# A change to a kernel

A Trainium2 kernel in raw Bass. Each change is traced through the code before it is run; then its result is given, and at the end why.

## The inputs

The reference program's inputs, by name, type and shape:

~~~text
x: float32 [8, 128, 256]
ctx_2048: float32 [8, 128, 256]
g_xattn: float32 [2]
g_ffn: float32 [2]
L0_xattn_ssm_kernel: float32 [16, 256]
L0_xattn_D: float32 [16]
L0_ffn_base_W: float32 [256, 256]
L0_ffn_router_W: float32 [32, 256]
L0_ffn_A: float32 [64, 256]
L0_ffn_B: float32 [256, 64]
L0_ffn_biases: float32 [64]
L1_xattn_wq: float32 [256, 256]
L1_xattn_bq: float32 [256]
L1_xattn_wkv: float32 [512, 256]
L1_xattn_bkv: float32 [512]
L1_xattn_wp: float32 [256, 256]
L1_xattn_bp: float32 [256]
L1_ffn_gate: float32 [8, 256]
L1_ffn_expert_bias: float32 [8]
L1_ffn_w1: float32 [8, 128, 256]
L1_ffn_w2: float32 [8, 256, 128]
L1_ffn_w3: float32 [8, 128, 256]
L1_ffn_shared_w1: float32 [128, 256]
L1_ffn_shared_w2: float32 [256, 128]
L1_ffn_shared_w3: float32 [128, 256]
~~~

## The kernel

This version passes the check below. Parts that the changes do not touch are left out, as marked.

~~~python
from contextlib import ExitStack
import concourse.bass as bass
from concourse import mybir
F32 = mybir.dt.float32
BF16 = mybir.dt.bfloat16
ALU = mybir.AluOpType
ACT = mybir.ActivationFunctionType
AX = mybir.AxisListType
P = 128
VW = 32
NB = 8
DM = 256
NH0, HD0 = 16, 8
NL = DM // P
NH1, HD1 = 16, 16
NR, RP, TOPK = 64, 2, 8
NE, HID = 8, 128
GT = 4
NG = NB // GT
EPS = 1e-5
QMAX = 127.0
SMIN = 1e-8
LORA = TOPK * 16.0 / TOPK
ROUND = 1.5 * 2.0 ** 23
GONE = -3.0e38
FULL = 3.0e38
NS = 14
RING = 6
XS = 4
D_AT, BIAS_AT = 0, NH0
BV_AT = BIAS_AT + NR
BP_AT = BV_AT + DM
EB_AT = BP_AT + DM
G_AT = EB_AT + NE
ROWS = G_AT + 4
class Steps:
    def __init__(self, eng, sem):
        self.eng, self.sem, self.n = eng, sem, 0
    def mark(self, ins):
        ins.then_inc(self.sem, 1)
        self.n += 1
    def wait(self):
        self.eng.wait_ge(self.sem, self.n)
def build(nc, x, ctxr, kern, consts, rows, cols, wff, bt, wkv, wqp, gate, w1, w3, w2, sw1, sw3, sw2, out):
    with ExitStack() as ctx:
        def sb(name, shape, dt=F32):
            return ctx.enter_context(nc.sbuf_tensor(name, shape, dt))
        def sem(name):
            return ctx.enter_context(nc.semaphore(name))
        PS = ctx.enter_context(nc.psum_tensor("PS", [P, 8, 512], F32))
        X = sb("X", [P, NB, DM])
        CT = sb("CT", [P, NL, NB, P])
        T_R = sb("T_R", [P, NH0 * 2 * P])
# ... lines 54 to 56 left out
        WST = sb("WST", [P, 2, 2048])
        QT = sb("QT", [P, NL, NB, P])
        CON = sb("CON", [P, 2 * P + 2])
        ROW = sb("ROW", [P, ROWS])
        COL = sb("COL", [P, 4])
        WFF = sb("WFF", [P, NL, 352])
        BT = sb("BT", [NR, DM])
        WKV = sb("WKV", [P, NL, 2 * DM])
        WQP = sb("WQP", [P, 4, DM])
        IDB = sb("IDB", [P, P], BF16)
        KP = sb("KP", [NH0, 384])
        lagged = nc.dram_tensor("lagged", [NH0, 384], F32).ap()
        TG = sb("TG", [P, 4])
        NMR = sb("NMR", [P, NB])
        MV = sb("MV", [P, NB, 2])
        ST6 = sb("ST6", [P, NB, 6])
        RS = sb("RS", [P, NB])
        LNV = sb("LNV", [P, NB])
        EPSC = sb("EPSC", [P, 1])
        WS = sb("WS", [P, 4])
        WR = sb("WR", [P, 4])
        SWPB = sb("SWPB", [P, DM])
        BPG = sb("BPG", [P, DM])
        ONES = sb("ONES", [P, P])
        SM = sb("SM", [P, 512])
        I = CON[:, 0:P]
        T = T_R[:, :].rearrange("p (h c) -> p h c", h=NH0)
        J = CON[:, P:2 * P]
        KV = R1[:, 0:RING * 1024].rearrange("p (s c n) -> p s c n", s=RING, c=NL * NB)
        PR = R2[:, :].rearrange("p (c i h j) -> p c i h j", c=NL * NB, i=8, h=NH0)
        MASK = CON[:, 2 * P:2 * P + 2]
        def carve(region, at=0):
            at = [at]
            def take(n, dt=F32):
                a = at[0]
                words = n if dt is F32 else n // 2
                at[0] += words
                v = region[:, a:a + words]
                return v if dt is F32 else v.bitcast(dt)
            return take
        t = carve(T_R)
        FZ = t(2 * DM).rearrange("p (a d) -> p a d", a=2)
        FZT = t(2 * DM).rearrange("p (a k n) -> p a k n", a=2, k=NL)
        FE = t(2 * 32).rearrange("p (a n) -> p a n", a=2)
        FE1 = t(2 * 32).rearrange("p (a n) -> p a n", a=2)
        FS = t(2 * 32).rearrange("p (a n) -> p a n", a=2)
        FL = t(2 * NR).rearrange("p (a n) -> p a n", a=2)
        FR = t(2 * NR).rearrange("p (a n) -> p a n", a=2)
        FSP = t(2 * NR).rearrange("p (a n) -> p a n", a=2)
        FM8 = t(2 * 8).rearrange("p (a n) -> p a n", a=2)
        FSUM = t(2)
        FRS = t(2)
        FMG = t(2 * NR).rearrange("p (a n) -> p a n", a=2)
        FMT = t(2 * P).rearrange("p (a n) -> p a n", a=2)
        t = carve(R1)
        KT = t(NB * 2 * P).rearrange("p (c b m) -> p c b m", b=NB, c=2)
        V = t(NB * NH1 * VW).rearrange("p (b h d) -> p b h d", b=NB, h=NH1)
# ... lines 114 to 119 left out
        GW = t(NL * NE).rearrange("p (k n) -> p k n", k=NL)
        HST = t(512)
        XPB = t(NB * DM).rearrange("p (b d) -> p b d", b=NB)
        Z0 = XPB
        t = carve(R3)
        WQI = t(4 * DM, BF16).rearrange("p (w k n) -> p w k n", w=2, k=NL)
        WQT = t(4 * DM).rearrange("p (a n) -> p a n", a=4)
        WQB = t(4 * DM, BF16).rearrange("p (a n) -> p a n", a=4)
        DG = t(2 * P).rearrange("p (a n) -> p a n", a=2)
        t = carve(R2)
        AZ = t(2 * DM).rearrange("p (a d) -> p a d", a=2)
        AT_ = t(2 * DM).rearrange("p (a d) -> p a d", a=2)
        AQ = t(2 * DM, BF16).rearrange("p (a d) -> p a d", a=2)
        AQT = t(2 * DM, BF16).rearrange("p (a k n) -> p a k n", a=2, k=NL)
        AQH = t(2 * DM).rearrange("p (a c n) -> p a c n", a=2, c=2)
        O = t(2 * DM).rearrange("p (a d) -> p a d", a=2)
        OT_ = t(2 * DM).rearrange("p (a d) -> p a d", a=2)
        OQ = t(2 * DM, BF16).rearrange("p (a d) -> p a d", a=2)
        OQT = t(2 * DM, BF16).rearrange("p (a k n) -> p a k n", a=2, k=NL)
        KBD = t(2 * 4 * P).rearrange("p (a c s m) -> p a c s m", a=2, c=2, s=2)
        SS = t(2 * 16 * P).rearrange("p (a k m) -> p a k m", a=2, k=16)
        ET = t(2 * 16 * P).rearrange("p (a k n) -> p a k n", a=2, k=16)
# ... lines 142 to 144 left out
        Y = t(2 * DM).rearrange("p (a d) -> p a d", a=2)
        OTS = t(2 * 512).rearrange("p (a n) -> p a n", a=2)
        t = carve(R2)
        MX = QT[:, :, :, :].rearrange("p a b n -> p (a b n)").rearrange("p (b d) -> p b d", b=NB)
        s_at = carve(SS[:, :, :, :].rearrange("p a k m -> p (a k m)"))
        XB = s_at(XS * GT * DM, BF16).rearrange("p (a b d) -> p a b d", a=XS, b=GT)
        XBT = s_at(XS * NL * 512, BF16).rearrange("p (a j k n) -> p a j k n", a=XS, j=GT, k=NL)
        t2 = carve(CT[:, :, :, :].rearrange("p a b n -> p (a b n)"))
        MZT = t2(NG * NL * 512).rearrange("p (g k n) -> p g k n", g=NG, k=NL)
        HS = t(2 * 512).rearrange("p (a n) -> p a n", a=2)
        HT = t(2 * 512, BF16).rearrange("p (a n) -> p a n", a=2)
        AM, AS, AR = SM[:, 0:8], SM[:, 8:16], SM[:, 16:24]
        OM, OS, OR = SM[:, 24:32], SM[:, 32:40], SM[:, 40:48]
        MX1 = SM[:, 48:48 + 32].rearrange("p (a k) -> p a k", a=2)
        RO = SM[:, 80:80 + 32].rearrange("p (a k) -> p a k", a=2)
        take = carve(SM, 112)
        GE, GE1, GS, GM = (take(GT * NE).rearrange("p (b n) -> p b n", b=GT) for _ in range(4))
        GR, GL = (take(GT * NS).rearrange("p (b n) -> p b n", b=GT) for _ in range(2))
        GG = take(NB * NE).rearrange("p (b n) -> p b n", b=NB)
        L = {n: sem("ld_" + n) for n in ("x0", "x1", "kern", "lag", "g", "ctx", "k0", "k1", "k2", "k3", "con", "row", "col", "wff", "bt", "wkv",
# ... lines 165 to 198 left out
        f_ex, f_rt, f_mt, f_me, f_lo, x2 = (sem(n) for n in (
# ... lines 200 to 204 left out
            "x2"))
        ones_s = sem("ones_s")
        v_ones = sem("v_ones")
        v_b = sem("v_b")
# ... lines 209 to 214 left out
            "a_zq"))
        a_tr, a_zt, a_mm, a_q0, a_qt, a_q = (sem(n) for n in (
            "a_tr",
            "a_zt",
            "a_mm",
            "a_q0",
            "a_qt",
            "a_q"))
        a_s0 = sem("a_s0")
        a_s, a_mx, a_sub, a_et, a_ex, a_pv = (sem(n) for n in (
            "a_s",
            "a_mx",
            "a_sub",
            "a_et",
            "a_ex",
            "a_pv"))
        o_pe, o_nt = sem("o_pe"), sem("o_nt")
        o_n, o_q, o_tr, o_ev, o_mm, o_y, x3 = (sem(n) for n in (
            "o_n",
# ... lines 234 to 240 left out
        y_d, x3_d = sem("y_d"), sem("x3_d")
        m_ln, m_rs, m_z, m_tr, m_zt, m_gl, m_ge, m_gt = (sem(n) for n in (
            "m_ln",
            "m_rs",
            "m_z",
            "m_tr",
            "m_zt",
            "m_gl",
            "m_ge",
            "m_gt"))
        e_xb, e_h, e_si, e_ht, e_acc = (sem(n) for n in (
            "e_xb",
            "e_h",
            "e_si",
            "e_ht",
            "e_acc"))
        e_xa, e_xd = sem("e_xa"), sem("e_xd")
        e_td = [sem("e_td%d" % n) for n in range(XS)]
        x4, stored = sem("x4"), sem("stored")
        last_si, last_ht, last_acc = sem("last_si"), sem("last_ht"), sem("last_acc")
        PREP = 15
        FOLD0 = 2
        FRT = 8
        AZT = 5
        ONT = 6
        LATE = 3
        MGT = 2 * GT + 4
        block = ctx.enter_context(nc.Block())
        AB = NL * NB
        CTH = CT[:, :, :, :].rearrange("p a b n -> p (a b) n")
        QTH = QT[:, :, :, :].rearrange("p a b n -> p (a b) n")
        def dve_has(h):
            return h % 4 == 0
        def upper(eng, h):
            k = CTH[:, :, HD0 * h:HD0 * h + HD0]
            return eng.tensor_tensor(KV[:, h % RING, :, 0:32].rearrange("p c (i j) -> p c i j", i=4),
                                     k[:, :, 0:4].unsqueeze(3).to_broadcast([P, AB, 4, 8]),
                                     k.unsqueeze(2).to_broadcast([P, AB, 4, 8]), ALU.mult)
        def lower(eng, h):
            k = CTH[:, :, HD0 * h + 4:HD0 * h + 8]
            return eng.tensor_tensor(KV[:, h % RING, :, 32:48].rearrange("p c (i j) -> p c i j", i=4),
                                     k.unsqueeze(3).to_broadcast([P, AB, 4, 4]),
                                     k.unsqueeze(2).to_broadcast([P, AB, 4, 4]), ALU.mult)
        def f_bank(b):
            return 5 if b == NB - 1 else 2 + b % 2
        def a_bank(b):
            return 4 if b < 2 else 6
        def o_bank(b):
            return 6 if b < NB - LATE else (b - NB + LATE) % 2
        def acc(g, j):
            return PS[:, ((0, 1), (6, 0))[g][j // 2], DM * (j % 2):DM * (j % 2) + DM]
        GE_AT = 3
        TC = [0, 2, 4, 10, NH0]
        PLAIN = 2
        UNITS = NG * (NE + 1)
        HALF = DM
        def gates_done(g):
            return MGT * (g + 1) - g
        def expert(v):
            return v - v // (NE + 1) - 1
        def unit(u):
            return u + 1 + u // NE
        @block.sync
        def _(sp):
            def lags(n, src):
                lo, hi = TC[n], TC[n + 1]
                sp.dma_start(T[:, lo:hi, :], bass.AP(src.tensor, lo * 384, [[1, P], [384, hi - lo], [1, 2 * P]])
                             ).then_inc(L["k%d" % n], 16)
            def rows_in(n):
                sp.dma_start(X[:, GT * n:GT * n + GT, :], x[:, GT * n:GT * n + GT, :]).then_inc(L["x%d" % n], 16)
            rows_in(0)
            sp.dma_start(CT[:, :, :, :], ctxr).then_inc(L["ctx"], 16)
            rows_in(1)
            lags(0, kern)
            sp.dma_start(WKV[:, :, :], wkv).then_inc(L["wkv"], 16)
            sp.wait_ge(L["lag"], 16)
            lags(1, lagged)
            lags(2, lagged)
            lags(3, lagged)
            sp.dma_start(WFF[:, :, :], wff).then_inc(L["wff"], 16)
            sp.dma_start(BT[:, :], bt).then_inc(L["bt"], 16)
            sp.dma_start(WST[:, 0, :].rearrange("p (k e n) -> p k e n", k=NL, e=NE), w1).then_inc(L["w1"], 16)
            sp.dma_start(WST[:, 1, :].rearrange("p (k e n) -> p k e n", k=NL, e=NE), w3).then_inc(L["w3"], 16)
            sp.wait_ge(wcast, 1)
            sp.dma_start(WST[:, 0, :].rearrange("p (e n) -> p e n", e=NE), w2).then_inc(L["w2"], 16)
            for name, dst, src in (("gate", GW, gate), ("sw1", SW1, sw1), ("sw3", SW3, sw3)):
                sp.dma_start(dst, src).then_inc(L[name], 16)
            sp.dma_start(SW2, sw2).then_inc(L["sw2"], 16)
            def store(b):
                sp.wait_ge(x4, b + 1)
                sp.dma_start(out[b], X[:, b, :]).then_inc(stored, 16)
            for u in range(NG * NE):
                if u == 0:
                    sp.wait_ge(a_et, 4 * NB)
                sp.wait_ge(e_xb, 2 * (u + 1))
                sp.wait_ge(e_xa, u + 1)
                sp.wait_ge(e_xd, u + 1)
                if u >= XS:
                    sp.wait_ge(e_h, 2 * (unit(u - XS) + 1))
                sp.dma_start(XBT[:, u % XS].rearrange("p j k n -> p (j k) n"),
                             XB[:, u % XS].rearrange("p j d -> p (j d)"), transpose=True).then_inc(e_td[u % XS], 16)
                if u >= NG * NE - GT:
                    store(u - (NG * NE - GT))
            for b in range(GT, NB):
                store(b)
            sp.wait_ge(stored, 16 * NB)
        @block.gpsimd
        def _(pool):
            nc.gpsimd.memset(ONES[:, :], 1.0).then_inc(ones_s, 1)
            nc.gpsimd.memset(EPSC[:, :], EPS).then_inc(ones_s, 1)
            nc.gpsimd.memset(GL[:, :, :], FULL).then_inc(ones_s, 1)
            pool.wait_ge(L["kern"], 16)
            nc.gpsimd.tensor_tensor(KP[:, P - 1:P], KP[:, P - 1:P], KP[:, 383:384], ALU.add).then_inc(lag0, 1)
            pool.wait_ge(L["ctx"], 16)
            for h in range(NH0):
                if not dve_has(h):
                    if h >= RING:
                        pool.wait_ge(conv, h - RING + 1)
                    if h == 3:
                        pool.wait_ge(nmr, 2)
                    upper(nc.gpsimd, h).then_inc(kv_p, 1)
                    lower(nc.gpsimd, h).then_inc(kv_p, 1)
            pool.wait_ge(conv, NH0)
            nc.gpsimd.memset(V[:, :, :, 16:17], 1.0).then_inc(v_ones, 1)
            nc.gpsimd.memset(V[:, :, :, 17:VW], 0.0).then_inc(v_ones, 1)
            def bias_values(b):
                pool.wait_ge(vev, b + 1)
                v = V[:, b, :, 0:HD1]
                nc.gpsimd.tensor_tensor(v, v, ROW[:, BV_AT:BV_AT + DM].rearrange("p (h d) -> p h d", h=NH1), ALU.add
                                        ).then_inc(v_b, 1)
            def block_keys(b):
                if b == 0:
                    pool.wait_ge(kev, 2)
                if b == GT:
                    pool.wait_ge(kev, 2 * NG)
                if b == 2:
                    pool.wait_ge(a_s0, 2)
                elif b > 2:
                    pool.wait_ge(a_s, b - 2)
                for c in range(2):
                    nc.gpsimd.tensor_tensor(KBD[:, b % 2, c], KT[:, c, b, :].unsqueeze(1).to_broadcast([P, 2, P]),
                                            MASK.unsqueeze(2).to_broadcast([P, 2, P]), ALU.mult).then_inc(kbd, 1)
            def bias_rows(b):
                pool.wait_ge(x2, b + 1)
                nc.gpsimd.tensor_tensor(XPB[:, b, :], X[:, b, :], BPG[:, :], ALU.add).then_inc(xpb, 1)
            def finish(b):
                pool.wait_ge(o_y, b + 1)
                nc.gpsimd.tensor_tensor(Y[:, b % 2, :], Y[:, b % 2, :], SWPB[:, :], ALU.mult).then_inc(o_sc, 1)
                pool.wait_ge(o_sc, b + 1)
                nc.gpsimd.tensor_tensor(X[:, b, :], Y[:, b % 2, :], XPB[:, b, :], ALU.add).then_inc(x3, 1)
            def expert_rows(u):
                g, e = divmod(u, NE)
                pool.wait_ge(m_gt, gates_done(g))
                if u == 0:
                    pool.wait_ge(a_et, 4 * NB)
                if u >= XS:
                    pool.wait_ge(e_td[u % XS], 16 * (u // XS))
                for j in range(2):
                    b = GT * g + j
                    nc.gpsimd.tensor_scalar(XB[:, u % XS, j, :], MX[:, b, :], GG[:, b, e:e + 1], 1.0,
                                            ALU.mult, ALU.mult).then_inc(e_xb, 1)
            def fold_sums(b):
                pool.wait_ge(prod, 3 * NH0)
                pair = PR[:, :, :, :, :].rearrange("p (a b) i h j -> p b a (i h j)", a=NL)[:, b]
                nc.gpsimd.tensor_tensor(pair[:, :, 0:512], pair[:, :, 0:512], pair[:, :, 512:1024], ALU.add
                                        ).then_inc(fold, 1)
            fold_sums(FOLD0)
            bias_values(0)
            fold_sums(FOLD0 + 1)
            for b in range(1, NB - 2):
                bias_values(b)
                if b + FOLD0 + 1 < NB:
                    fold_sums(b + FOLD0 + 1)
            pool.wait_ge(prep, PREP)
            pool.wait_ge(isum, NB)
            block_keys(0)
            bias_values(NB - 2)
            bias_values(NB - 1)
            block_keys(1)
            for b in range(NB - 2):
                bias_rows(b)
            pool.wait_ge(v_dg, 3)
            for b in range(2, NB):
                block_keys(b)
                if b < 4:
                    bias_rows(b + NB - 4)
                if b >= 5:
                    finish(b - 5)
            for b in range(NB - 5, NB - LATE):
                finish(b)
            expert_rows(0)
            expert_rows(1)
            for u in range(2, NG * NE):
                expert_rows(u)
        @block.scalar
        def _(act):
            act.dma_start(KP[:, :], kern).then_inc(L["kern"], 16)
            act.dma_start(CON[:, :], consts).then_inc(L["con"], 16)
            act.dma_start(ROW[:, :], rows.to_broadcast([P, ROWS])).then_inc(L["row"], 16)
            nc.scalar.preload_act_table_set("natural_log_exp_and_others")
            act.wait_ge(lag0, 1)
            act.dma_start(lagged, KP[:, :]).then_inc(L["lag"], 16)
            act.wait_ge(ones_s, 2)
            def rstd(sem_in, count, lo, hi, done, base):
                act.wait_ge(sem_in, count)
                nc.scalar.activation(LNV[:, lo:hi], MV[:, lo:hi, 1:2].rearrange("p a b -> p (a b)"), ACT.Ln,
                                     bias=EPSC[:, 0:1]).then_inc(done, 1)
                act.wait_ge(done, base + 1)
                nc.scalar.activation(RS[:, lo:hi], LNV[:, lo:hi], ACT.Exp, scale=-0.5).then_inc(done, 1)
            for n in range(2):
                rstd(ln0, NB * (n + 1), GT * n, GT * n + GT, rstd0, 2 * n)
                if n == 1:
# ... lines 453 to 455 left out
                for b in range(GT * n, GT * n + GT):
                    nc.scalar.activation(Z0[:, b, :], X[:, b, :], ACT.Identity, bias=NMR[:, b:b + 1],
                                         scale=RS[:, b:b + 1]).then_inc(z0, 1)
            act.dma_start(COL[:, :], cols).then_inc(L["col"], 16)
            act.dma_start(WQP[:, :, :], wqp).then_inc(L["wqp"], 16)
# ... lines 461 to 465 left out
            for c in range(4):
                act.wait_ge(prep, 3 + 3 * (c + 1))
                nc.scalar.activation(WQB[:, c, :], WQT[:, c, :], ACT.Copy, bias=-ROUND).then_inc(wq_b, 1)
            act.wait_ge(wtr, 1)
            nc.scalar.copy(WQI[:, :, :, :], PS[:, 6, :].bitcast(BF16).rearrange("p (w k n) -> p w k n", w=2, k=NL)
                           ).then_inc(wev, 1)
            def keys_out(u):
                g, c = divmod(u, 2)
                act.wait_ge(ktr, u + 1)
                nc.scalar.activation(KT[:, c, GT * g:GT * g + GT, :],
                                     PS[:, 4, :].rearrange("p (b m) -> p b m", b=GT),
                                     ACT.Identity, bias=COL[:, 2 + c:3 + c]).then_inc(kev, 1)
            def values_out(b):
                if b == 0:
                    act.wait_ge(v_ones, 2)
                act.wait_ge(vtr, b + 1)
                nc.scalar.copy(V[:, b, :, 0:HD1], PS[:, 5, 0:DM].rearrange("p (h d) -> p h d", h=NH1)
                               ).then_inc(vev, 1)
            def f_rstd(b):
                rstd(f_ln, 2 * (b + 1), b, b + 1, f_rs, 2 * b)
            def f_evac(b):
                act.wait_ge(f_tr, b + 1)
                nc.scalar.copy(FZT[:, b % 2, :, :],
                               PS[:, f_bank(b), 0:DM].rearrange("p (k n) -> p k n", k=NL)
                               ).then_inc(f_zt, 1)
            def f_exp(b):
                act.wait_ge(f_mm, b + 1)
                nc.scalar.activation(FE[:, b % 2, :], PS[:, 6 + b % 2, 0:32], ACT.Exp, scale=-1.0
                                     ).then_inc(f_ex, 1)
            def f_mev(b):
                act.wait_ge(f_mt, b + 1)
                nc.scalar.activation(FMT[0:NR, b % 2, :], PS[0:NR, f_bank(b), 0:P], ACT.Copy, scale=LORA
                                     ).then_inc(f_me, 1)
            def a_rstd(b):
                rstd(a_ln, 2 * (b + 1), b, b + 1, a_rs, 2 * b)
            def a_zq_(b):
                act.wait_ge(a_z, AZT * (b + 1))
                nc.scalar.activation(AQ[:, b % 2, :], AT_[:, b % 2, :], ACT.Copy, bias=-ROUND).then_inc(a_zq, 1)
            def a_zt_(b):
                act.wait_ge(a_tr, b + 1)
                nc.scalar.copy(AQT[:, b % 2, :, :],
                               PS[:, a_bank(b), 0:P].bitcast(BF16).rearrange("p (k n) -> p k n", k=NL)
                               ).then_inc(a_zt, 1)
            def a_q0_(b):
                act.wait_ge(a_mm, b + 1)
                nc.scalar.activation(Q0[:, b % 2, :], PS[:, a_bank(b), P:P + DM], ACT.Copy, scale=AS[:, b:b + 1]
                                     ).then_inc(a_q0, 1)
            def a_q_(b):
                act.wait_ge(a_qt, b + 1)
                for c in range(2):
                    nc.scalar.activation(AQH[:, b % 2, c, :], PS[:, a_bank(b), P * c:P * c + P], ACT.Identity,
                                         bias=COL[:, c:c + 1], scale=WS[:, c:c + 1]).then_inc(a_q, 1)
            def a_exp(b, k):
                act.wait_ge(a_et, 4 * b + k + 1)
                nc.scalar.activation(ET[:, b % 2, 4 * k:4 * k + 4, :],
                                     PS[:, 4 + k % 2, :].rearrange("p (h n) -> p h n", h=4), ACT.Exp
                                     ).then_inc(a_ex, 1)
            def o_pe_(b):
                act.wait_ge(a_pv, b + 1)
                nc.scalar.copy(OTS[:, b % 2, :], PS[:, 7, :]).then_inc(o_pe, 1)
            def o_q_(b):
                act.wait_ge(o_n, ONT * (b + 1))
                nc.scalar.activation(OQ[:, b % 2, :], OT_[:, b % 2, :], ACT.Copy, bias=-ROUND).then_inc(o_q, 1)
            def o_y_(b):
                act.wait_ge(o_mm, b + 1)
                if 2 <= b < NB - 1:
                    act.wait_ge(x3, b - 1)
                elif b == NB - 1:
                    act.wait_ge(x3_d, 1)
                nc.scalar.activation(Y[:, b % 2, :], PS[:, o_bank(b), P:P + DM], ACT.Copy, scale=OS[:, b:b + 1]
                                     ).then_inc(o_y, 1)
            def o_ev_(b):
                act.wait_ge(o_tr, b + 1)
                nc.scalar.copy(OQT[:, b % 2, :, :],
                               PS[:, o_bank(b), 0:P].bitcast(BF16).rearrange("p (k n) -> p k n", k=NL)
                               ).then_inc(o_ev, 1)
            def m_rstd(b):
                rstd(m_ln, 2 * (b + 1), b, b + 1, m_rs, 2 * b)
            def m_zt_(b):
                act.wait_ge(m_tr, b + 1)
                nc.scalar.copy(MZT[:, b // GT, :, P * (b % GT):P * (b % GT) + P],
                               PS[:, 6, 0:DM].rearrange("p (k n) -> p k n", k=NL)).then_inc(m_zt, 1)
            def m_ge_(g):
                act.wait_ge(m_gl, g + 1)
                if g >= 1:
                    act.wait_ge(m_gt, gates_done(g - 1))
                logits = PS[:, 6, 0:GT * NE].rearrange("p (b n) -> p b n", b=GT)
                if g == 0:
                    nc.scalar.activation(GE[:, :, :], logits, ACT.Exp, scale=-1.0).then_inc(m_ge, 1)
                else:
                    nc.scalar.activation(GE[:, :, :], logits, ACT.Tanh, scale=0.5).then_inc(m_ge, 1)
# ... lines 557 to 582 left out
            for s in range(NB):
# ... lines 584 to 586 left out
                    a_exp(s - 1, 0)
                if s >= 5:
                    m_rstd(s - 5)
                if s >= 3:
                    o_q_(s - 3)
                if s + 2 < NB:
                    a_q0_(s + 2)
                if s >= 1:
                    a_exp(s - 1, 1)
                if s + 2 < NB:
                    a_q_(s + 2)
                if 1 <= s < NB - 3:
                    a_rstd(s + 3)
                if s >= 1:
                    a_exp(s - 1, 2)
                    a_exp(s - 1, 3)
                if s >= 3:
                    o_ev_(s - 3)
                if s + 3 < NB:
# ... lines 606 to 612 left out
            def last_rows(u):
                g, e = divmod(u, NE)
                b = GT * g + GT - 1
                act.wait_ge(m_gt, gates_done(g))
                if u == 0:
                    act.wait_ge(a_et, 4 * NB)
                if u >= XS:
                    act.wait_ge(e_td[u % XS], 16 * (u // XS))
                nc.scalar.activation(XB[:, u % XS, GT - 1, :], MX[:, b, :], ACT.Copy, scale=GG[:, b, e:e + 1]
                                     ).then_inc(e_xa, 1)
            def silu(v):
                act.wait_ge(e_h, 2 * v + 1)
                if v >= 2:
                    act.wait_ge(e_ht, v - 1)
                nc.scalar.activation(HS[:, v % 2, :], PS[:, 2 + 2 * (v % 2), :], ACT.Silu).then_inc(e_si, 1)
# ... lines 628 to 670 left out
        def _(dve):
            V_ = nc.vector
            st = Steps(dve, ln0)
            def head_products(h):
                if h >= RING:
                    dve.wait_ge(conv, h - RING + 1)
                upper(V_, h).then_inc(kv_d, 1)
                lower(V_, h).then_inc(kv_d, 1)
            def toeplitz(h):
                if h in TC:
                    dve.wait_ge(L["k%d" % TC.index(h)], 16)
                V_.scalar_tensor_tensor(T[:, h, 0:P], J, ROW[:, D_AT + h:D_AT + h + 1], T[:, h, 0:P],
                                        ALU.mult, ALU.add).then_inc(toep, 1)
            def q_out(b):
                dve.wait_ge(qtr, b + 1)
                V_.tensor_scalar(QT[:, :, b, :], PS[:, 4 + b % 4, 0:DM].rearrange("p (a n) -> p a n", a=NL),
                                 TG[:, 0:1], None, ALU.mult).then_inc(qt, 1)
            def units_of(h):
                if h == 0:
# ... lines 690 to 692 left out
                C = PS[:, at:at + 2, :].rearrange("p a (b c) -> p (a b) c", b=NB)
                q = QTH[:, :, HD0 * h:HD0 * h + HD0]
                CU = C[:, :, 0:32].rearrange("p c (i j) -> p c i j", i=4)
# ... lines 696 to 702 left out
            def stats(n):
                dve.wait_ge(L["x%d" % n], 16)
                for b in range(GT * n, GT * n + GT):
                    st.mark(V_.bn_stats(ST6[:, b, :], X[:, b, :]))
                st.wait()
                for b in range(GT * n, GT * n + GT):
                    st.mark(V_.bn_aggr(MV[:, b, :], ST6[:, b, :]))
            def shifts(n):
                dve.wait_ge(rstd0, 2 * n + 2)
                half = slice(GT * n, GT * n + GT)
                V_.scalar_tensor_tensor(NMR[:, half], MV[:, half, 0:1].rearrange("p a b -> p (a b)"), -1.0,
                                        RS[:, half], ALU.mult, ALU.mult).then_inc(nmr, 1)
            stats(0)
            shifts(0)
# ... lines 717 to 737 left out
            def scales(c):
                pr.wait()
                pr.mark(V_.tensor_scalar(WS[:, c:c + 1], WR[:, c:c + 1], 1.0 / QMAX, SMIN, ALU.mult, ALU.max))
                pr.wait()
                pr.mark(V_.reciprocal(WR[:, c:c + 1], WS[:, c:c + 1]))
                pr.wait()
                pr.mark(V_.tensor_scalar(WQT[:, c, :], WQP[:, c, :], WR[:, c:c + 1], ROUND, ALU.mult, ALU.add))
# ... lines 745 to 763 left out
            def f_x1(b):
                dve.wait_ge(isum, b + 1)
                V_.tensor_tensor(X[:, b, :], X[:, b, :], PS[:, b % 2, 0:DM], ALU.add).then_inc(x1, 1)
            def f_stats(b, k):
                if k == 0:
                    dve.wait_ge(x1, b + 1)
                    s_ln.mark(V_.bn_stats(ST6[:, b, :], X[:, b, :]))
                else:
                    s_ln.wait()
                    s_ln.mark(V_.bn_aggr(MV[:, b, :], ST6[:, b, :]))
            def f_rows(b):
                dve.wait_ge(f_rs, 2 * (b + 1))
                if b >= 2:
                    dve.wait_ge(f_tr, b - 1)
                V_.tensor_scalar(FZ[:, b % 2, :], X[:, b, :], MV[:, b, 0:1], RS[:, b:b + 1], ALU.subtract, ALU.mult
                                 ).then_inc(f_z, 1)
# ... lines 780 to 803 left out
            def f_out(b):
                dve.wait_ge(f_lo, b + 1)
                V_.scalar_tensor_tensor(X[:, b, :], PS[:, 6 + b % 2, 96:352], TG[:, 2:3], X[:, b, :], ALU.mult,
                                        ALU.add).then_inc(x2, 1)
            s_al, s_az, s_on = Steps(dve, a_ln), Steps(dve, a_z), Steps(dve, o_n)
            def a_stats(b, k):
                if k == 0:
                    dve.wait_ge(x2, b + 1)
                    s_al.mark(V_.bn_stats(ST6[:, b, :], X[:, b, :]))
                else:
                    s_al.wait()
                    s_al.mark(V_.bn_aggr(MV[:, b, :], ST6[:, b, :]))
            def a_quant(b, k):
                a, s = b % 2, s_az
                s.wait()
                if k == 0:
                    dve.wait_ge(a_rs, 2 * (b + 1))
                    s.mark(V_.tensor_scalar(AZ[:, a, :], X[:, b, :], MV[:, b, 0:1], RS[:, b:b + 1],
                                            ALU.subtract, ALU.mult))
                elif k == 1:
                    s.mark(V_.tensor_reduce(AM[:, b:b + 1], AZ[:, a, :], AX.X, ALU.max, apply_absolute_value=True))
                elif k == 2:
                    s.mark(V_.tensor_scalar(AS[:, b:b + 1], AM[:, b:b + 1], 1.0 / QMAX, SMIN, ALU.mult, ALU.max))
                elif k == 3:
                    s.mark(V_.reciprocal(AR[:, b:b + 1], AS[:, b:b + 1]))
                else:
                    if b >= 2:
                        dve.wait_ge(a_zq, b - 1)
                    s.mark(V_.tensor_scalar(AT_[:, a, :], AZ[:, a, :], AR[:, b:b + 1], ROUND, ALU.mult, ALU.add))
            S4 = PS[:, 0:4, :].rearrange("p g (k m) -> p (g k) m", k=4)
            def a_max(b, c):
                if b == 0:
                    dve.wait_ge(a_s0, c + 1)
                else:
                    dve.wait_ge(a_s, b)
                V_.tensor_reduce(MX1[:, b % 2, 8 * c:8 * c + 8], S4[:, 8 * c:8 * c + 8, :], AX.X, ALU.max
                                 ).then_inc(a_mx, 1)
            def a_subtract(b, c):
                a, ks = b % 2, slice(8 * c, 8 * c + 8)
                dve.wait_ge(a_mx, 2 * b + c + 1)
                if b >= 2:
                    dve.wait_ge(a_et, 4 * (b - 2) + 2 * c + 2)
                V_.tensor_tensor(SS[:, a, ks, :], S4[:, ks, :], MX1[:, a, ks].unsqueeze(2).to_broadcast([P, 8, P]),
                                 ALU.subtract).then_inc(a_sub, 1)
            def o_norm(b, k):
                a, s = b % 2, s_on
                o = PS[:, 7, :].rearrange("p (h d) -> p h d", h=NH1)
                s.wait()
                if k == 0:
                    dve.wait_ge(o_nt, b + 1)
                    s.mark(V_.reciprocal(RO[:, a, :], o[:, :, 16:17].rearrange("p h d -> p (h d)")))
                elif k == 1:
                    s.mark(V_.tensor_tensor(O[:, a, :].rearrange("p (h d) -> p h d", h=NH1), o[:, :, 0:16],
                                            RO[:, a, :].unsqueeze(2).to_broadcast([P, NH1, HD1]), ALU.mult))
                elif k == 2:
                    s.mark(V_.tensor_reduce(OM[:, b:b + 1], O[:, a, :], AX.X, ALU.max, apply_absolute_value=True))
                elif k == 3:
                    s.mark(V_.tensor_scalar(OS[:, b:b + 1], OM[:, b:b + 1], 1.0 / QMAX, SMIN, ALU.mult, ALU.max))
                elif k == 4:
                    s.mark(V_.reciprocal(OR[:, b:b + 1], OS[:, b:b + 1]))
                else:
                    if b >= 2:
                        dve.wait_ge(o_q, b - 1)
                    s.mark(V_.tensor_scalar(OT_[:, a, :], O[:, a, :], OR[:, b:b + 1], ROUND, ALU.mult, ALU.add))
            s_ml, s_mg = Steps(dve, m_ln), Steps(dve, m_gt)
            def m_stats(b, k):
                if k == 0:
                    if b < NB - LATE:
                        dve.wait_ge(x3, b + 1)
                    else:
                        dve.wait_ge(x3_d, b - (NB - LATE) + 1)
                    s_ml.mark(V_.bn_stats(ST6[:, b, :], X[:, b, :]))
                else:
                    s_ml.wait()
                    s_ml.mark(V_.bn_aggr(MV[:, b, :], ST6[:, b, :]))
            def m_rows(b):
                dve.wait_ge(m_rs, 2 * (b + 1))
                V_.tensor_scalar(MX[:, b, :], X[:, b, :], MV[:, b, 0:1], RS[:, b:b + 1], ALU.subtract, ALU.mult
                                 ).then_inc(m_z, 1)
# ... lines 883 to 991 left out
            def finish(b):
                dve.wait_ge(o_y, b + 1)
                V_.tensor_tensor(Y[:, b % 2, :], Y[:, b % 2, :], SWPB[:, :], ALU.mult).then_inc(y_d, 1)
                dve.wait_ge(xpb, b + 1)
                dve.wait_ge(y_d, b - (NB - LATE) + 1)
                V_.tensor_tensor(X[:, b, :], Y[:, b % 2, :], XPB[:, b, :], ALU.add).then_inc(x3_d, 1)
            def third_rows(u):
                g, e = divmod(u, NE)
                b = GT * g + 2
                dve.wait_ge(m_gt, gates_done(g))
                if u == 0:
                    dve.wait_ge(a_et, 4 * NB)
                if u >= XS:
                    dve.wait_ge(e_td[u % XS], 16 * (u // XS))
                V_.tensor_scalar(XB[:, u % XS, 2, :], MX[:, b, :], GG[:, b, e:e + 1], 1.0, ALU.mult, ALU.mult
                                 ).then_inc(e_xd, 1)
            dve.wait_ge(ones_s, 3)
            o_norm(NB - 2, 0)
            m_rows(NB - 5)
            o_norm(NB - 2, 1)
            m_stats(NB - 4, 0)
            o_norm(NB - 2, 2)
            m_stats(NB - 4, 1)
            for k in range(3, 6):
                o_norm(NB - 2, k)
            finish(NB - 3)
# ... lines 1018 to 1044 left out
            for v in range(UNITS):
# ... lines 1046 to 1070 left out
                if v == NE + 1:
                    g = 0
                    dve.wait_ge(e_acc, NE + 1)
                    for j in range(GT):
                        b = GT * g + j
                        V_.scalar_tensor_tensor(X[:, b, :], acc(g, j),
                                                TG[:, 3:4], X[:, b, :], ALU.mult, ALU.add).then_inc(x4, 1)
        @block.tensor
        def _(pe):
            M = nc.tensor.matmul
            TR = nc.tensor.transpose
            def q_transposes(bs):
                for b in bs:
                    pe.wait_ge(z0, b + 1)
                    if b >= 4:
                        pe.wait_ge(qt, b - 3)
                    for a in range(NL):
                        ins = TR(PS[:, 4 + b % 4, P * a:P * a + P], Z0[:, b, P * a:P * a + P], I)
                    ins.then_inc(qtr, 1)
            def convolve(h):
# ... lines 1091 to 1106 left out
                M(two, T[:, h, P:2 * P], kv[:, 0:NB], start=True, stop=False)
                M(two, T[:, h, 0:P], kv[:, NB:2 * NB], start=False, stop=True).then_inc(conv, 1)
            pe.wait_ge(L["con"], 16)
            q_transposes(range(GT))
# ... lines 1111 to 1115 left out
            def keys(u, k):
                g, c = divmod(u, 2)
                if k == 0:
                    if u >= 1:
                        pe.wait_ge(kev, u)
                    else:
                        pe.wait_ge(prod, 3 * NH0)
                ins = M(PS[:, 4, :], WKV[:, k, P * c:P * c + P],
                        CT[:, k, GT * g:GT * g + GT, :], start=(k == 0), stop=(k == NL - 1))
                if k == NL - 1:
                    ins.then_inc(ktr, 1)
            def values(b, k):
                if k == 0 and b >= 1:
                    pe.wait_ge(vev, b)
                ins = M(PS[:, 5, 0:DM], CT[:, k, b, :], WKV[:, k, DM:2 * DM], start=(k == 0), stop=(k == NL - 1))
                if k == NL - 1:
                    ins.then_inc(vtr, 1)
# ... lines 1133 to 1141 left out
            pe.wait_ge(v_dg, 2)
            pe.wait_ge(ones_s, 1)
            for c in range(2):
                ins = M(PS[:, 7, P * c:P * c + P], ONES[:, :], DG[:, c, :], start=True, stop=True)
# ... lines 1146 to 1160 left out
            def f_transpose(b):
                pe.wait_ge(f_z, b + 1)
                if b >= 2:
                    pe.wait_ge(f_me, b - 1)
                if b == NB - 1:
                    pe.wait_ge(vev, NB)
                for k in range(NL):
                    ins = TR(PS[:, f_bank(b), P * k:P * k + P], FZ[:, b % 2, P * k:P * k + P], I)
                ins.then_inc(f_tr, 1)
            def f_dense(b):
                pe.wait_ge(f_zt, b + 1)
                if b >= 2:
                    pe.wait_ge(x2, b - 1)
                elif b == 1:
                    pe.wait_ge(v_dg, 3)
                else:
                    pe.wait_ge(wev, 1)
                for k in range(NL):
                    ins = M(PS[:, 6 + b % 2, 0:352], FZT[:, b % 2, k, :], WFF[:, k, :],
                            start=(k == 0), stop=(k == NL - 1))
                ins.then_inc(f_mm, 1)
            def f_mid_t(b):
                pe.wait_ge(f_rt, FRT * (b + 1))
                TR(PS[0:NR, f_bank(b), 0:P], FMG[:, b % 2, :], I).then_inc(f_mt, 1)
            def f_lora(b):
                pe.wait_ge(f_me, b + 1)
                M(PS[:, 6 + b % 2, 96:352], FMT[0:NR, b % 2, :], BT[:, :], start=False, stop=True,
                  skip_group_check=True).then_inc(f_lo, 1)
            pe.wait_ge(L["wff"], 16)
            pe.wait_ge(L["bt"], 16)
# ... lines 1191 to 1203 left out
            def a_transpose(b):
                pe.wait_ge(a_zq, b + 1)
                chain_free(b - 2)
                for k in range(NL):
                    at = 64 * k
                    ins = TR(PS[:, a_bank(b), at:at + 64].bitcast(BF16), AQ[:, b % 2, P * k:P * k + P], IDB[:, :])
                ins.then_inc(a_tr, 1)
            def a_project(b):
                pe.wait_ge(a_zt, b + 1)
                for k in range(NL):
                    ins = M(PS[:, a_bank(b), P:P + DM], AQT[:, b % 2, k, :], WQI[:, 0, k, :], start=(k == 0),
                            stop=(k == NL - 1))
                ins.then_inc(a_mm, 1)
            def a_q_transpose(b):
                pe.wait_ge(a_q0, b + 1)
                for c in range(2):
                    ins = TR(PS[:, a_bank(b), P * c:P * c + P], Q0[:, b % 2, P * c:P * c + P], I)
                ins.then_inc(a_qt, 1)
            def first_scores(half):
                pe.wait_ge(a_q, 2)
                pe.wait_ge(kbd, 2)
                pe.wait_ge(x1, NB)
                if half == 1:
                    pe.wait_ge(f_me, NB - 1)
                for c in range(2):
                    for r in (2 * half, 2 * half + 1):
                        rows = slice(VW * r, VW * r + VW)
                        ins = M(PS[:, r, 2 * P * c:2 * P * c + 2 * P], AQH[rows, 0, c, :],
                                KBD[rows, 0, c].rearrange("p s m -> p (s m)"), start=True, stop=True)
                ins.then_inc(a_s0, 1)
            def a_scores(b):
                pe.wait_ge(a_q, 2 * (b + 1))
                pe.wait_ge(kbd, 2 * (b + 1))
                pe.wait_ge(a_sub, 2 * b)
                for c in range(2):
                    for r in range(4):
                        rows = slice(VW * r, VW * r + VW)
                        ins = M(PS[:, r, 2 * P * c:2 * P * c + 2 * P], AQH[rows, b % 2, c, :],
                                KBD[rows, b % 2, c].rearrange("p s m -> p (s m)"), start=True, stop=True)
                ins.then_inc(a_s, 1)
            def a_turn(b, k):
                pe.wait_ge(a_sub, 2 * b + k // 2 + 1)
                if b == 0:
                    pe.wait_ge((a_q, f_me)[k % 2], (4, NB)[k % 2])
                if 4 * b + k >= 2:
                    pe.wait_ge(a_ex, 4 * b + k - 1)
                for h in range(4):
                    ins = TR(PS[:, 4 + k % 2, P * h:P * h + P], SS[:, b % 2, 4 * k + h, :], I)
                ins.then_inc(a_et, 1)
            def place(h):
                return 4 * (h % 8 // 2) + 2 * (h // 8) + h % 2
            def a_values(b, k):
                if b >= 1 and k == 0:
                    pe.wait_ge(o_n, ONT * (b - 1) + 2)
                elif k == 0:
                    pe.wait_ge(x2, NB)
                pe.wait_ge(a_ex, 4 * b + 2 * (k % 2) + 2)
                pe.wait_ge(v_b, b + 1)
                for n in range(4):
                    ins = M(PS[VW * n:VW * n + VW, 7, P * k:P * k + P], V[:, b, 4 * k + n, :],
                            ET[:, b % 2, place(4 * k + n), :], start=True, stop=True)
                if k == 3:
                    ins.then_inc(a_pv, 1)
            def o_rows(b):
                pe.wait_ge(o_pe, b + 1)
                for k in range(4):
                    ins = TR(PS[:, 7, P * k:P * k + P], OTS[:, b % 2, P * k:P * k + P], I)
                ins.then_inc(o_nt, 1)
            def o_transpose(b):
# ... lines 1273 to 1277 left out
                elif b < NB - 1:
                    pe.wait_ge(a_sub, 2 * NB - 1)
                else:
                    pe.wait_ge(o_y, NB - 2)
# ... lines 1282 to 1285 left out
            def o_project(b):
                pe.wait_ge(o_ev, b + 1)
                for k in range(NL):
                    ins = M(PS[:, o_bank(b), P:P + DM], OQT[:, b % 2, k, :], WQI[:, 1, k, :], start=(k == 0),
                            stop=(k == NL - 1))
                ins.then_inc(o_mm, 1)
# ... lines 1292 to 1323 left out
            def m_transpose(b):
                pe.wait_ge(m_z, b + 1)
                if b < NB - 5:
                    pe.wait_ge(o_y, b + 3)
                elif b == GT:
                    pe.wait_ge(m_ge, 1)
                else:
                    pe.wait_ge(m_zt, b)
                for k in range(NL):
                    ins = TR(PS[:, 6, P * k:P * k + P], MX[:, b, P * k:P * k + P], I)
                ins.then_inc(m_tr, 1)
            def m_logits(g):
                if g == 0:
                    pe.wait_ge(L["gate"], 16)
                pe.wait_ge(m_zt, GT * (g + 1))
                for j in range(GT):
                    for k in range(NL):
                        ins = M(PS[:, 6, NE * j:NE * j + NE], MZT[:, g, k, P * j:P * j + P], GW[:, k, :],
                                start=(k == 0), stop=(k == NL - 1))
                ins.then_inc(m_gl, 1)
# ... lines 1344 to 1372 left out
                    m_transpose(s - 5)
            def e_hidden(v, n):
                g, e = divmod(v, NE + 1)
                if e >= 1 and n == 0:
                    pe.wait_ge(e_td[expert(v) % XS], 16 * (expert(v) // XS + 1))
                if v >= 2:
                    pe.wait_ge((e_si, e_ht)[n], v - 1)
                elif n == 0 and v == 0:
                    pe.wait_ge(a_sub, 2 * NB)
                elif n == 0:
                    pe.wait_ge(a_ex, 4 * NB)
                w, sw = ((W1, SW1), (W3, SW3))[n]
                for k in range(NL):
                    lhs = w[:, k, e - 1, :] if e >= 1 else sw[:, k, :]
                    rhs = XBT[:, expert(v) % XS, :, k, :] if e >= 1 else MZT[:, g, k, :]
                    ins = M(PS[:, 2 + 2 * (v % 2) + n, :], lhs, rhs, start=(k == 0), stop=(k == NL - 1))
                ins.then_inc(e_h, 1)
            def e_out(v):
                g, e = divmod(v, NE + 1)
# ... lines 1392 to 1445 left out
_OUT = ((8, 128, 256), "float32")
def kernel(**inputs):
# ... lines 1448 to 1450 left out
    def chunks(w):
        return np.ascontiguousarray(w.reshape(-1, P, w.shape[-1]).transpose(1, 0, 2))
# ... lines 1453 to 1483 left out
    args = [nc.dram_tensor(k, v.shape, mybir.dt.from_np(v.dtype), kind="ExternalInput").ap() for k, v in a.items()]
    y = nc.dram_tensor("y", _OUT[0], F32, kind="ExternalOutput").ap()
# ... lines 1486 to 1489 left out
~~~

## The check

Each version is built for the chip and then run in the instruction-level simulator with its race detector on. The run must end, and the outputs must be finite and agree with the reference within bounds. A version can fail by a data race, a semaphore race, a deadlock, NaN or inf, wrong values, a read of memory that it has not written, or a refusal by the build. The simulator fills memory that was never written with NaN and refuses most reads of bytes that still belong to an earlier tile.

## Change 1, to the kernel above

~~~diff
--- before.py
+++ after.py
@@ -73,6 +73,7 @@
         RS = sb("RS", [P, NB])
         LNV = sb("LNV", [P, NB])
         EPSC = sb("EPSC", [P, 1])
+        HALFM = sb("HALFM", [P, 1])
         WS = sb("WS", [P, 4])
         WR = sb("WR", [P, 4])
         SWPB = sb("SWPB", [P, DM])
@@ -254,6 +255,7 @@
             "e_si",
             "e_ht",
             "e_acc"))
+        m_rp = sem("m_rp")
         e_xa, e_xd = sem("e_xa"), sem("e_xd")
         e_td = [sem("e_td%d" % n) for n in range(XS)]
         x4, stored = sem("x4"), sem("stored")
@@ -347,6 +349,7 @@
         @block.gpsimd
         def _(pool):
             nc.gpsimd.memset(ONES[:, :], 1.0).then_inc(ones_s, 1)
+            nc.gpsimd.memset(HALFM[:, :], -0.5).then_inc(ones_s, 1)
             nc.gpsimd.memset(EPSC[:, :], EPS).then_inc(ones_s, 1)
             nc.gpsimd.memset(GL[:, :, :], FULL).then_inc(ones_s, 1)
             pool.wait_ge(L["kern"], 16)
@@ -388,6 +391,11 @@
                 nc.gpsimd.tensor_tensor(Y[:, b % 2, :], Y[:, b % 2, :], SWPB[:, :], ALU.mult).then_inc(o_sc, 1)
                 pool.wait_ge(o_sc, b + 1)
                 nc.gpsimd.tensor_tensor(X[:, b, :], Y[:, b % 2, :], XPB[:, b, :], ALU.add).then_inc(x3, 1)
+            def late_rstd(b):
+                pool.wait_ge(m_ln, 2 * (b + 1))
+                nc.gpsimd.tensor_scalar(LNV[:, b:b + 1], MV[:, b, 1:2], EPS, None, ALU.add).then_inc(m_rp, 1)
+                pool.wait_ge(m_rp, 2 * (b - NB + LATE) + 1)
+                nc.gpsimd.tensor_tensor(RS[:, b:b + 1], LNV[:, b:b + 1], HALFM[:, 0:1], ALU.pow).then_inc(m_rp, 1)
             def expert_rows(u):
                 g, e = divmod(u, NE)
                 pool.wait_ge(m_gt, gates_done(g))
@@ -428,6 +436,8 @@
                     finish(b - 5)
             for b in range(NB - 5, NB - LATE):
                 finish(b)
+            for b in range(NB-LATE,NB):
+                late_rstd(b)
             expert_rows(0)
             expert_rows(1)
             for u in range(2, NG * NE):
@@ -440,7 +450,7 @@
             nc.scalar.preload_act_table_set("natural_log_exp_and_others")
             act.wait_ge(lag0, 1)
             act.dma_start(lagged, KP[:, :]).then_inc(L["lag"], 16)
-            act.wait_ge(ones_s, 2)
+            act.wait_ge(ones_s, 3)
             def rstd(sem_in, count, lo, hi, done, base):
                 act.wait_ge(sem_in, count)
                 nc.scalar.activation(LNV[:, lo:hi], MV[:, lo:hi, 1:2].rearrange("p a b -> p (a b)"), ACT.Ln,
@@ -1005,7 +1015,7 @@
                     dve.wait_ge(e_td[u % XS], 16 * (u // XS))
                 V_.tensor_scalar(XB[:, u % XS, 2, :], MX[:, b, :], GG[:, b, e:e + 1], 1.0, ALU.mult, ALU.mult
                                  ).then_inc(e_xd, 1)
-            dve.wait_ge(ones_s, 3)
+            dve.wait_ge(ones_s, 4)
             o_norm(NB - 2, 0)
             m_rows(NB - 5)
             o_norm(NB - 2, 1)
~~~

### Trace

1. Hunks in order.
- New SBUF tensor `HALFM`, [128, 1] fp32.
- New semaphore `m_rp`.
- Pool: `memset(HALFM, -0.5)` inserted second, incrementing `ones_s`.
- Pool: new `late_rstd(b)`: waits `m_ln`, `m_rp`; reads `MV[:, b, 1:2]`, `HALFM`; writes `LNV[:, b]`, `RS[:, b]`; uses `ALU.add`, `ALU.pow`.
- Pool: `late_rstd` for b = 5, 6, 7, between `finish(4)` and `expert_rows(0)`.
- ACT: `ones_s` wait 2 to 3.
- DVE: `ones_s` wait 3 to 4.

2. Space. `HALFM` adds 4 bytes per partition. The sizes of R1, R2, R3 are left out, so no total can be formed. One semaphore is added; the Trainium skill ("Trainium Architecture — The Big Picture") gives 256 per NeuronCore, and the printed declarations number around a hundred.

3. `ones_s`. The increments now come from ONES, HALFM, EPSC, GL, four in all. ACT needs EPSC, the third, and waits for 3. DVE needs GL, the fourth, and waits for 4, which covers all. PE keeps `pe.wait_ge(ones_s, 1)` for ONES, still the first. Each partial count names the same memset position relative to its target as before: all increments come from one engine, and each core handles its own 16 partitions in queue order. The counts line up with the renumbering.

4. Who writes HALFM before its first read? The memset is Pool's second instruction; the first read is the `pow` in `late_rstd(5)`. Pool has no wait on `ones_s`, but the read follows `pool.wait_ge(m_ln, 12)`. `m_stats(5, ...)` runs on DVE after `finish(NB - 3)`, as it waits on `x3_d >= 1`, and that lies after `dve.wait_ge(ones_s, 4)`. The chain memset → `ones_s` → DVE → `m_ln` → Pool closes it.

5. Counts inside `late_rstd`. `2 * (b - NB + LATE) + 1`: b = 5 waits `m_rp >= 1`, having incremented once; b = 6 waits 3 after increments 1, 2, 3; b = 7 waits 5. Each wait is met by the add of the same b, and only Pool increments `m_rp`. The `m_ln` waits are 12, 14, 16. `m_stats` marks twice per block, so 16 is the final count and `bn_aggr` of block b is mark 2(b+1), provided the stats go in block order. The read of `MV[:, b, 1:2]` is ordered behind that `bn_aggr`.

6. Operands. All are SBUF, fp32, [128, 1], starting at partition 0, so GpSimd can reach them. Whether GpSimd accepts `ALU.pow` in `tensor_tensor`, or `tensor_scalar` with a float immediate and `None`, the Trainium skill does not say. A refusal by the build is possible and cannot be decided from the printed lines.

7. Does the change move the late rstd from ACT to Pool, or duplicate it? The diff has no hunk that removes an `m_rstd` call and none in `m_rows`. `m_rows(b)` still opens with `dve.wait_ge(m_rs, 2 * (b + 1))`. For b = 5, 6, 7 this needs `m_rs` at 12, 14, 16. The printed incrementer of `m_rs` is `m_rstd` through `rstd(m_ln, 2 * (b + 1), b, b + 1, m_rs, 2 * b)`, two per block. The printed ACT loop gives `m_rstd(s - 5)` for s = 5..7, blocks 0..2. The calls for blocks 3..7 are in left-out lines; what is printed is that `expert_rows`, `third_rows`, `last_rows` and `m_transpose` together need MX for all eight blocks, which `m_rows` writes behind `m_rs`. The diff leaves those lines unchanged, so ACT keeps writing `LNV[:, b]` and `RS[:, b]` for the late blocks.

8. Block 5, both engines. After `m_ln` reaches 12:
- ACT: `act.wait_ge(m_ln, 12)`, `Ln` writes `LNV[:, 5:6]`, `m_rs` to 11; waits 11; `Exp` reads `LNV[:, 5:6]`, writes `RS[:, 5:6]`, `m_rs` to 12.
- Pool: `pool.wait_ge(m_ln, 12)`, add writes `LNV[:, 5:6]`, `m_rp` to 1; `pow` reads it, writes `RS[:, 5:6]`.
Is there an edge from Pool to ACT? `m_rp` is waited on only by Pool itself. Pool's next increments seen elsewhere are `e_xb` in `expert_rows`, which waits on `m_gt` and comes later. Is there an edge from ACT to Pool? Pool's waits before the add are `o_y >= 5` in `finish(4)`, `o_sc`, and `m_ln >= 12`. `o_y_(4)` must precede `m_rstd(5)` on ACT, since `m_rstd(5)` depends on `x3_d >= 1`, hence on `o_y >= 6`. `m_ln` reaching 12 precedes ACT's `Ln`. Neither places ACT's write before Pool's. The two writes of `LNV[:, 5]` are released by the same count and nothing orders them.

9. Readers of RS. `m_rows(5)` on DVE reads `RS[:, 5:6]` after `m_rs >= 12` and never waits on `m_rp`. Pool's `pow` writes those bytes with no edge to or from that read. This second race follows from printed lines alone: the definition of `m_rows` and the body of `late_rstd`.

10. Values. ACT stores ln(var + eps) in LNV, Pool stores var + eps. A crossing gives ACT exp(-0.5·(var + eps)), a wrong scale, or gives Pool a power of a logarithm, NaN where the logarithm is negative. These depend on timing and come after the unordered writes.

11. Blocks 6 and 7. Pool waits for `m_ln` 14 and 16; ACT's `m_rstd(6)` and `m_rstd(7)` wait for the same counts. The same write-write and write-read pairs occur on columns 6 and 7.

12. Deadlock? Pool now holds `expert_rows(0)` until `m_ln >= 16`, that is `m_stats(7, 1)`. That needs `x3_d >= 3`, DVE `finish(7)`, `o_y >= 8` and `xpb >= 8`; Pool issues all `bias_rows` earlier. A cycle would need DVE, ACT or PE to wait on expert work fed by `e_xb` before block 7 finishes. The chain is `e_xb` → SP transpose → `e_td` → `e_hidden` for e ≥ 1 on PE. Whether PE places such an `e_hidden` before `o_project(7)`, or DVE places an `e_h`-dependent step before `m_stats(7)`, is decided in left-out lines. In any case `late_rstd(5)` needs only `m_ln >= 12` and executes before Pool blocks on 14 or 16.

13. Neighbours on Pool. Before: `finish(4)` writes `X[:, 4]` and Y, disjoint from LNV, RS and MV. After: `expert_rows(0)` touches MX, GG and XB, also disjoint. Earlier users of column 5 of LNV and RS (the latest are `a_rstd(5)` and `a_quant(5, 0)`) precede `m_ln >= 12` through the attention chain of block 5, so no older access conflicts.

14. Weighing. A build refusal of `ALU.pow` on GpSimd would come first but is not shown. The unordered accesses to `LNV[:, 5]` and `RS[:, 5]` among Pool, ACT and DVE lack an ordering edge on every schedule and arise at block 5, ahead of a possible stall at block 7 and ahead of any wrong or NaN value. The forecast is a data race.

Verdict before the run: it fails with a data race (chance of passing: 5 in 100).

### Result

The version failed with a data race.

~~~text
RaceCondition: Single-core race (core 0)
WRITE(LNV) without proper synchronization with prior op READ(LNV) which is Pool instruction #86, but this WRITE is only synchronized with Pool instructions through #84.
Prior Instruction I-304 :  PL TensorTensor wait:S[m_rp]>=1 out=[dt.float32@RS_set+5:[[8, 128], [1, 1]]] in=[dt.float32@LNV_set+5:[[8, 128], [1, 1]], dt.float32@HALFM_set:[[1, 128], [1, 1]]] op=AluOpType.pow  update:S[m_rp]++1
Current Instruction I-792 : ACT Activation wait:S[m_ln]>=12 out=[dt.float32@LNV_set+5:[[8, 128], [1, 1]]] in=[dt.float32@MV_set+11:[[16, 128], [1, 1]], dt.float32@EPSC_set:[[1, 128], [1, 1]], 1, 0] func=ActivationFunctionType.Ln  update:S[m_rs]++1
~~~

## Trying a fix

Step 8 found this fault: I-304 is Pool's `pow` reading `LNV[:, 5]` at `m_rp` 1; I-792 is ACT's `Ln` overwriting it at `m_ln` 12. `m_rstd` must leave blocks 5 to 7 to Pool, and `m_rows` must await each `pow`, closing step 9's race.

~~~diff
--- before.py
+++ after.py
@@ -551,5 +551,6 @@
                                ).then_inc(o_ev, 1)
             def m_rstd(b):
-                rstd(m_ln, 2 * (b + 1), b, b + 1, m_rs, 2 * b)
+                if b < NB - LATE:
+                    rstd(m_ln, 2 * (b + 1), b, b + 1, m_rs, 2 * b)
             def m_zt_(b):
                 act.wait_ge(m_tr, b + 1)
@@ -888,5 +889,8 @@
                     s_ml.mark(V_.bn_aggr(MV[:, b, :], ST6[:, b, :]))
             def m_rows(b):
-                dve.wait_ge(m_rs, 2 * (b + 1))
+                if b < NB - LATE:
+                    dve.wait_ge(m_rs, 2 * (b + 1))
+                else:
+                    dve.wait_ge(m_rp, 2 * (b - NB + LATE) + 2)
                 V_.tensor_scalar(MX[:, b, :], X[:, b, :], MV[:, b, 0:1], RS[:, b:b + 1], ALU.subtract, ALU.mult
                                  ).then_inc(m_z, 1)
~~~

Pool becomes the only late writer of `LNV` and `RS`, and `m_rows` waits for `m_rp` 2, 4 and 6, exactly the three `pow` completions. No tensor is added. The left-out late calls likely go through `m_rstd`; a direct wait on `m_rs` there would hang. `expert_rows(0)` now follows block 7's statistics, a deadlock only if those depend on expert work. The `pow` values are untested. A pass is likelier than not. Chance of passing: 77 in 100.

The patched version passed the check.

The pass confirms that ACT's late `Ln` went through `m_rstd`, a guess at left-out lines, that the `pow` values agree with the reference, and that nothing deadlocks; the patched version was not run on a chip. The patch cures the fault and keeps the offload, giving up no part of the change. The `m_rows` hunk follows from step 9, and the `m_rstd` hunk needs it too: without ACT's late calls `m_rs` stops at 10, so the old wait for 12 would never end. No run tested either hunk alone.

## Why change 1 failed

The deciding rule comes from the Trainium skill ("Trainium Architecture — The Big Picture"): engines synchronize only through semaphores, and unsynced access to the same memory is a real hazard. Before the change ACT wrote these late columns and `m_rs` ordered its `Ln`, its `Exp` and DVE's read. A chip would be exposed too (not run): the engines store different quantities in one column, so a crossing gives a wrong `RS`.

The trace in hindsight. One count is off: step 2 puts the printed semaphore declarations at around a hundred, but they come to about 75 and the rest stand in left-out lines; this did not bear on the verdict. Steps 7 and 8 decided it, and both hold. Step 8 stressed the two writes of `LNV[:, 5]`; the message reports Pool's `pow` read against ACT's write, the crossing described in step 10.

Step 7 rested on left-out lines for `m_rstd(5)`; I-792 shows that ACT still ran the `Ln` of block 5, and the patched run that it came through `m_rstd`. The doubt of step 6 is settled for the build: it accepted `ALU.pow` and the `tensor_scalar` with `None`, which settles nothing about the chip. The deadlock doubt of step 12 is settled in the simulator: the patched version keeps `late_rstd` ahead of `expert_rows(0)` and ran to its end. The message does not name the races of steps 9 and 11; the patched version orders those accesses as well, so no run showed them alone.

To carry over. When a change adds a step on a new engine to take over work, check that the diff also removes the old engine's call and moves the consumer's wait to the new semaphore. Two engines released by the same count, with no semaphore ordering them, race on any bytes that both access and at least one writes.
